# Layer-norm 1 statistics deferred to the next self-attention window on the vector engine, with the pool engine's window reordered to match

A Trainium2 kernel in raw Bass, reviewed for correctness before it was run.

## The reference

~~~python
import numpy as np
import jax
import jax.numpy as jnp
def _softmax(x, axis=-1):
    return jax.nn.softmax(x, axis=axis)
def _gelu(x):
    return jax.nn.gelu(x, approximate=True)
def _silu(x):
    return jax.nn.silu(x)
def _sigmoid(x):
    return jax.nn.sigmoid(x)
def _layernorm(x, axis=-1, eps=1e-05):
    m = jnp.mean(x, axis=axis, keepdims=True)
    v = jnp.var(x, axis=axis, keepdims=True)
    return (x - m) / jnp.sqrt(v + eps)
def _scatter_add(tgt, idx, src, axis=0):
    return tgt.at[idx].add(src)
def _segment_sum(src, seg, n):
    return jax.ops.segment_sum(src, seg, n)
kernel_name = 'mk_decoder_postln_d1_seqx_r4_a7bde1'
def setup_inputs(seed: int=0):
    np.random.seed(seed)
    _w = jnp.asarray
    def _rec_inputs():
        import jax
        import jax.numpy as jnp
        _rk = jax.random.key(seed)
        x = -0.0002928 + 1 * jax.random.normal(jax.random.fold_in(_rk, 1), (16, 100, 256), jnp.float32)
        _lenS = 100 - jax.random.randint(jax.random.fold_in(_rk, 7), (16,), 0, max(1, 100 // 4) + 1, jnp.int32)
        _lenS2 = 361 - jax.random.randint(jax.random.fold_in(_rk, 8), (16,), 0, max(1, 361 // 4) + 1, jnp.int32)
        _ctx_1024P = jax.random.normal(jax.random.fold_in(_rk, 11), (16, 16, 256), jnp.float32)
        _ctx_1024c = jax.random.dirichlet(jax.random.fold_in(_rk, 511), 0.3 * jnp.ones((16,), jnp.float32), (16, 361))
        _ctx_1024t = jnp.einsum('bsk,bkd->bsd', _ctx_1024c, _ctx_1024P)
        _ctx_1024t = _ctx_1024t * jax.lax.rsqrt(jnp.mean(jnp.square(_ctx_1024t)) + 1e-12) * 0.953939
        ctx_1024 = -1.39393e-06 + 0.999914 * (_ctx_1024t + 0.3 * jax.random.normal(jax.random.fold_in(_rk, 611), (16, 361, 256), jnp.float32))
        return (x, ctx_1024)
    x, ctx_1024 = _rec_inputs()
    def _L0_attn_setup():
        import jax, jax.numpy as jnp
        import numpy as np
        H = 8
        SPARSITY = 0.1
        key = jax.random.key(seed)
        ks = jax.random.split(key, 16)
        B, S, D = (2, 512, 256)
        g2 = H * H
        std = 0.02
        inp = {'x': jax.random.normal(ks[0], (B, S, D), dtype=jnp.float32), 'Wq': jax.random.normal(ks[1], (D, D)) * std, 'bq': jnp.zeros((D,)), 'Wk': jax.random.normal(ks[2], (D, D)) * std, 'bk': jnp.zeros((D,)), 'Wv': jax.random.normal(ks[3], (D, D)) * std, 'bv': jnp.zeros((D,)), 'Wo': jax.random.normal(ks[4], (D, D)) * std, 'bo': jnp.zeros((D,)), 'Wd': jax.random.normal(ks[5], (g2, g2)) * std, 'bd': jnp.zeros((g2,)), 'Wg': jax.random.normal(ks[6], (g2, D)) * std, 'bg': jnp.zeros((g2,)), 'Wgp': jax.random.normal(ks[7], (D, g2)) * std, 'bgp': jnp.zeros((D,))}
        return inp
    _L0_attn_all = _L0_attn_setup()
    _L0_attn_in = {k: v for k, v in _L0_attn_all.items() if k in ('Wq', 'bq', 'Wk', 'bk', 'Wv', 'bv', 'Wo', 'bo', 'Wd', 'bd', 'Wg', 'bg', 'Wgp', 'bgp')}
    del _L0_attn_all
    def _L0_xattn_setup():
        import jax, jax.numpy as jnp
        import numpy as np
        MODEL_DIM = 256
        NUM_HEADS = 16
        HEAD_DIM = MODEL_DIM // NUM_HEADS
        SCALE = HEAD_DIM ** (-0.5)
        key = jax.random.key(seed)
        ks = jax.random.split(key, 8)
        B, LQ, LC = (2, 512, 512)
        std = MODEL_DIM ** (-0.5)
        return {'query': jax.random.normal(ks[0], (B, LQ, MODEL_DIM), jnp.float32), 'context': jax.random.normal(ks[1], (B, LC, MODEL_DIM), jnp.float32), 'Wq': jax.random.normal(ks[2], (MODEL_DIM, MODEL_DIM), jnp.float32) * std, 'bq': jnp.zeros((MODEL_DIM,), jnp.float32), 'Wkv': jax.random.normal(ks[3], (MODEL_DIM, 2 * MODEL_DIM), jnp.float32) * std, 'bkv': jnp.zeros((2 * MODEL_DIM,), jnp.float32), 'Wout': jax.random.normal(ks[4], (MODEL_DIM, MODEL_DIM), jnp.float32) * std, 'bout': jnp.zeros((MODEL_DIM,), jnp.float32)}
    _L0_xattn_all = _L0_xattn_setup()
    _L0_xattn_in = {k: v for k, v in _L0_xattn_all.items() if k in ('Wq', 'bq', 'Wkv', 'bkv', 'Wout', 'bout')}
    del _L0_xattn_all
    def _L0_ffn_setup():
        import jax, jax.numpy as jnp
        import numpy as np
        DIM = 256
        def _reference_tuple_inner(x, W_r, W_k, W_v, mu_r, mu_k):
            B, T, C = x.shape
            x_prev = jnp.concatenate([jnp.zeros((B, 1, C), x.dtype), x[:, :-1, :]], axis=1)
            xr = mu_r * x + (1.0 - mu_r) * x_prev
            xk = mu_k * x + (1.0 - mu_k) * x_prev
            r = jax.nn.sigmoid(jnp.einsum('btc,dc->btd', xr, W_r))
            k = jnp.einsum('btc,dc->btd', xk, W_k)
            k_act = jnp.square(jax.nn.relu(k))
            out = r * jnp.einsum('btc,dc->btd', k_act, W_v)
            new_state = x[:, -1, :]
            return (out, new_state)
        key = jax.random.key(seed)
        ks = jax.random.split(key, 6)
        B, T, C = (8, 512, DIM)
        x = jax.random.normal(ks[0], (B, T, C), dtype=jnp.float32)
        s = 1.0 / np.sqrt(C)
        W_r = jax.random.uniform(ks[1], (C, C), jnp.float32, -s, s)
        W_k = jax.random.uniform(ks[2], (C, C), jnp.float32, -s, s)
        W_v = jax.random.uniform(ks[3], (C, C), jnp.float32, -s, s)
        mu_r = jax.random.uniform(ks[4], (C,), jnp.float32)
        mu_k = jax.random.uniform(ks[5], (C,), jnp.float32)
        return {'x': x, 'W_r': W_r, 'W_k': W_k, 'W_v': W_v, 'mu_r': mu_r, 'mu_k': mu_k}
    _L0_ffn_all = _L0_ffn_setup()
    _L0_ffn_in = {k: v for k, v in _L0_ffn_all.items() if k in ('W_r', 'W_k', 'W_v', 'mu_r', 'mu_k')}
    del _L0_ffn_all
    return {'x': x, 'ctx_1024': ctx_1024, 'L0_attn_Wq': _L0_attn_in['Wq'], 'L0_attn_bq': _L0_attn_in['bq'], 'L0_attn_Wk': _L0_attn_in['Wk'], 'L0_attn_bk': _L0_attn_in['bk'], 'L0_attn_Wv': _L0_attn_in['Wv'], 'L0_attn_bv': _L0_attn_in['bv'], 'L0_attn_Wo': _L0_attn_in['Wo'], 'L0_attn_bo': _L0_attn_in['bo'], 'L0_attn_Wd': _L0_attn_in['Wd'], 'L0_attn_bd': _L0_attn_in['bd'], 'L0_attn_Wg': _L0_attn_in['Wg'], 'L0_attn_bg': _L0_attn_in['bg'], 'L0_attn_Wgp': _L0_attn_in['Wgp'], 'L0_attn_bgp': _L0_attn_in['bgp'], 'L0_xattn_Wq': _L0_xattn_in['Wq'], 'L0_xattn_bq': _L0_xattn_in['bq'], 'L0_xattn_Wkv': _L0_xattn_in['Wkv'], 'L0_xattn_bkv': _L0_xattn_in['bkv'], 'L0_xattn_Wout': _L0_xattn_in['Wout'], 'L0_xattn_bout': _L0_xattn_in['bout'], 'L0_ffn_W_r': _L0_ffn_in['W_r'], 'L0_ffn_W_k': _L0_ffn_in['W_k'], 'L0_ffn_W_v': _L0_ffn_in['W_v'], 'L0_ffn_mu_r': _L0_ffn_in['mu_r'], 'L0_ffn_mu_k': _L0_ffn_in['mu_k']}
def reference(x, ctx_1024, L0_attn_Wq, L0_attn_bq, L0_attn_Wk, L0_attn_bk, L0_attn_Wv, L0_attn_bv, L0_attn_Wo, L0_attn_bo, L0_attn_Wd, L0_attn_bd, L0_attn_Wg, L0_attn_bg, L0_attn_Wgp, L0_attn_bgp, L0_xattn_Wq, L0_xattn_bq, L0_xattn_Wkv, L0_xattn_bkv, L0_xattn_Wout, L0_xattn_bout, L0_ffn_W_r, L0_ffn_W_k, L0_ffn_W_v, L0_ffn_mu_r, L0_ffn_mu_k):
    import jax
    import jax.numpy as jnp
    def _L0_attn_ref(x, Wq, bq, Wk, bk, Wv, bv, Wo, bo, Wd, bd, Wg, bg, Wgp, bgp):
        import jax, jax.numpy as jnp
        import numpy as np
        H = 8
        SPARSITY = 0.1
        B, S, D = x.shape
        Dh = D // H
        scale = Dh ** (-0.5)
        k = max(int(S * SPARSITY), 1)
        def heads(W, b):
            return (x @ W.T + b).reshape(B, S, H, Dh).transpose(0, 2, 1, 3)
        Q, K, V = (heads(Wq, bq), heads(Wk, bk), heads(Wv, bv))
        scores = jnp.einsum('bhqd,bhkd->bhqk', Q, K) * scale
        thr = jax.lax.top_k(scores, k)[0][..., k - 1:k]
        masked = jnp.where(scores >= thr, scores, -jnp.inf)
        probs = jax.nn.softmax(masked, axis=-1)
        attn = jnp.einsum('bhqk,bhkd->bhqd', probs, V)
        attn = attn.transpose(0, 2, 1, 3).reshape(B, S, D)
        g2 = H * H
        distilled = (attn.reshape(-1, g2) @ Wd.T + bd).reshape(B, S, D)
        gate = jax.nn.sigmoid(x.mean(axis=1) @ Wg.T + bg)
        gate = (gate @ Wgp.T + bgp)[:, None, :]
        mixed = gate * distilled + (1.0 - gate) * attn
        return mixed @ Wo.T + bo
    def _L0_xattn_ref(query, context, Wq, bq, Wkv, bkv, Wout, bout):
        import jax, jax.numpy as jnp
        import numpy as np
        MODEL_DIM = 256
        NUM_HEADS = 16
        HEAD_DIM = MODEL_DIM // NUM_HEADS
        SCALE = HEAD_DIM ** (-0.5)
        B, LQ, _ = query.shape
        LC = context.shape[1]
        H, D = (NUM_HEADS, HEAD_DIM)
        q = query @ Wq + bq
        kv = context @ Wkv + bkv
        kv = kv.reshape(B, LC, H, D, 2)
        k = jnp.transpose(kv[..., 0], (0, 2, 1, 3))
        v = jnp.transpose(kv[..., 1], (0, 2, 1, 3))
        q = jnp.transpose(q.reshape(B, LQ, H, D), (0, 2, 1, 3))
        scores = jnp.einsum('bhid,bhjd->bhij', q, k) * SCALE
        attn = jax.nn.softmax(scores, axis=-1)
        out = jnp.einsum('bhij,bhjd->bhid', attn, v)
        out = jnp.transpose(out, (0, 2, 1, 3)).reshape(B, LQ, H * D)
        return out @ Wout + bout
    def _L0_ffn_ref(x, W_r, W_k, W_v, mu_r, mu_k):
        import jax, jax.numpy as jnp
        import numpy as np
        DIM = 256
        def _reference_tuple_inner(x, W_r, W_k, W_v, mu_r, mu_k):
            B, T, C = x.shape
            x_prev = jnp.concatenate([jnp.zeros((B, 1, C), x.dtype), x[:, :-1, :]], axis=1)
            xr = mu_r * x + (1.0 - mu_r) * x_prev
            xk = mu_k * x + (1.0 - mu_k) * x_prev
            r = jax.nn.sigmoid(jnp.einsum('btc,dc->btd', xr, W_r))
            k = jnp.einsum('btc,dc->btd', xk, W_k)
            k_act = jnp.square(jax.nn.relu(k))
            out = r * jnp.einsum('btc,dc->btd', k_act, W_v)
            new_state = x[:, -1, :]
            return (out, new_state)
        return _reference_tuple_inner(x, W_r, W_k, W_v, mu_r, mu_k)[0]
    x = _layernorm(x + _L0_attn_ref(x, L0_attn_Wq, L0_attn_bq, L0_attn_Wk, L0_attn_bk, L0_attn_Wv, L0_attn_bv, L0_attn_Wo, L0_attn_bo, L0_attn_Wd, L0_attn_bd, L0_attn_Wg, L0_attn_bg, L0_attn_Wgp, L0_attn_bgp), axis=-1)
    x = _layernorm(x + _L0_xattn_ref(x, ctx_1024, L0_xattn_Wq, L0_xattn_bq, L0_xattn_Wkv, L0_xattn_bkv, L0_xattn_Wout, L0_xattn_bout), axis=-1)
    x = _layernorm(x + _L0_ffn_ref(x, L0_ffn_W_r, L0_ffn_W_k, L0_ffn_W_v, L0_ffn_mu_r, L0_ffn_mu_k), axis=-1)
    return x
_drawn_inputs = setup_inputs
def setup_inputs(seed=0):
    import zlib
    import numpy as np
    out = dict(_drawn_inputs(seed))
    spreads = {'L0_attn_bq': (0.0, 0.432),
     'L0_attn_bk': (0.0, 2.0),
     'L0_attn_bv': (0.0, 0.287),
     'L0_attn_bo': (0.0, 0.1),
     'L0_attn_bd': (0.0, 0.8),
     'L0_attn_bg': (0.0, 0.8),
     'L0_attn_bgp': (0.0, 0.8),
     'L0_xattn_bq': (0.0, 0.402),
     'L0_xattn_bkv': (0.0, 0.1),
     'L0_xattn_bout': (0.0, 0.1)}
    factors = {'L0_attn_Wd': 8.0, 'L0_attn_Wg': 28.433, 'L0_attn_Wgp': 8.0, 'L0_ffn_mu_r': 6.393}
    for name, (base, spread) in spreads.items():
        noise = np.random.default_rng([zlib.crc32(name.encode()), seed]).standard_normal(out[name].shape)
        drawn = base * np.exp(spread * noise) if base else spread * noise
        out[name] = jnp.asarray(drawn.astype(out[name].dtype))
    for name, factor in factors.items():
        out[name] = (out[name] * factor).astype(out[name].dtype)
    return out
~~~

## The kernel before

This version passed the check below.

Parts that the change does not touch are left out, as marked.

~~~python
import concourse.bass as bass
from concourse import mybir
from contextlib import ExitStack
F32 = mybir.dt.float32
F32R = mybir.dt.float32r
ACT = mybir.ActivationFunctionType
ALU = mybir.AluOpType
AX = mybir.AxisListType
B, S, D, SC = 16, 100, 256, 361
P = 128
C = D // P
SCP = SC + 1
H1, DH1 = 8, 32
HC1 = P // DH1
TOPK = max(int(S * 0.1), 1)
GATE = H1 * H1
H2, DH2 = 16, 16
NG = H2 // 2
KC = [(0, 128), (128, 128), (256, SC - 256)]
VW = 32
STACK = 3 + 3
EPS = 1e-5
SCALE1 = float(DH1) ** -0.5
SCALE2 = float(DH2) ** -0.5
QSW = 8 * S + 56
UNITS = 6
NPT = 2
NMX = 3
SLOTS = 6
W_NAMES = ["q1", "k1", "v1", "o1", "q2", "k2", "v2", "o2", "r", "k", "v"]
VEC = {n: i for i, n in enumerate(
    ["bq1_0", "bq1_1", "bk1_0", "bk1_1", "bq2_0", "bq2_1", "bk2_0", "bk2_1",
     "mur_0", "mur_1", "muk_0", "muk_1", "bgp_0", "bgp_1", "bv1_0", "bv1_1", "bd", "bg"])}
NVEC = len(VEC)
ROWS = ["bo1", "bv2", "bo2"]
def decoder_layer(nc, x, xT, ctxT, wpack, vecs, rows, wd, wg, wgp, consts, out):
    es = ExitStack()
    with es:
        def sb(name, shape, dt=F32):
            return es.enter_context(nc.sbuf_tensor(name, shape, dt))
        def sem(name):
            return es.enter_context(nc.semaphore(name))
        def two(make, name, *a):
            return [make(f"{name}{i}", *a) for i in range(2)]
        bank = [es.enter_context(nc.psum_tensor(f"bank{i}", [P, 512], F32)) for i in range(8)]
        w = sb("w", [P, len(W_NAMES), C, D])
        W = {n: w[:, i] for i, n in enumerate(W_NAMES)}
# ... lines 48 to 58 left out
        ROW = {n: rowb[:, i] for i, n in enumerate(ROWS)}
# ... lines 60 to 91 left out
        xbo = two(sb, "xbo", [S, D])
        y1 = sb("y1", [S, D])
        x1b = sb("x1b", [S, D])
        st = sb("st", [S, 6])
# ... lines 96 to 167 left out
        y1_ps, xbo_ok = sem("y1_ps"), sem("xbo_ok")
        ln1, ve1, rstd1 = sem("ln1"), sem("ve1"), sem("rstd1")
        x1T_ps, x1T_sb, x1_kept = sem("x1T_ps"), sem("x1T_sb"), sem("x1_kept")
        ctx_in = two(sem, "ctx_in")
# ... lines 172 to 199 left out
        N_CLEAR = 7
        block = es.enter_context(nc.Block())
        @block.sync
        def _(sp):
# ... lines 204 to 255 left out
            def window(b, par, cur=True, prev=True, prev2=True, nxt=True, nxt3=True):
                reused = not (isinstance(b, int) and b == 0)
                if prev:
                    max_row(b - 1, 1 - par, 1)
# ... lines 260 to 270 left out
            sp.wait_ge(ones_k_ok, 1)
            for t in range(2):
                sp.dma_start(ks[t][96:97].bitcast(F32), ones_k[:].bitcast(F32)).then_inc(ones_in, 16)
            for c in range(C):
                stack(0, 0, c, False)
            load_ctx(2, 0)
            window(0, 0, prev=False, prev2=False)
            window(1, 1, prev2=False)
            window(2, 0)
            window(3, 1)
            with sp.Fori(0, (B - 8) // 2) as i:
                for k in range(2):
                    window(2 * i + 4 + k, k)
            window(B - 4, 0)
            window(B - 3, 1, nxt3=False)
            window(B - 2, 0, nxt3=False)
            window(B - 1, 1, nxt=False, nxt3=False)
            window(B, 0, cur=False, nxt=False, nxt3=False)
            window(B + 1, 1, cur=False, prev=False, nxt=False, nxt3=False)
            sp.wait_ge(out_done[0], 16 * B // 2)
            sp.wait_ge(out_done[1], 16 * B // 2)
        @block.gpsimd
        def _(pool):
            pool.memset(ones_row[:], 1.0).then_inc(ones_ok, 1)
            pool.memset(mhalf[:], -0.5)
            def fetch_x(b, par, first):
                if first:
                    pool.wait_ge(x01_in, 16)
                else:
                    pool.wait_ge(v_ps, b - 1)
                pool.tensor_copy(xTb[par][:], xT_all[:, :, bass.ds(b * S, S)]).then_inc(xTb_ok, 1)
            def prepare_x(b, par, first):
                pool.wait_ge(x_in[par], 16 * (b // 2) + 16 if isinstance(b, int) else 8 * (b - par) + 16)
                if not first:
                    pool.wait_ge(ln1, 4 * (b - 2) + 1)
                pool.wait_ge(rows_ok, 2)
                pool.tensor_tensor(xbo[par][:], xin[par][:], ROW["bo1"][0:S], ALU.add).then_inc(xbo_ok, 1)
                if not first:
                    pool.wait_ge(mix_ok, b - 1)
                pool.wait_ge(gates_ok, 1)
                pool.tensor_copy(gb[par][:], gate_all[:, :, bass.ds(b, 1)].rearrange("p c a -> p (c a)")
                                 ).then_inc(gb_ok, 1)
            def spread_keys(b, first):
                if not first:
                    pool.wait_ge(s_ps, C * b)
                for c in range(C):
                    pool.wait_ge(qk_sb, 2 * C * b + c + 1)
                    pool.tensor_tensor(kbd[:, c], kt[:, c:c + 1, :].broadcast_to([P, HC1, S]),
                                       quad_mask.rearrange("p (j a) -> p j a", a=1).broadcast_to([P, HC1, S]),
                                       ALU.mult).then_inc(kbd_ok, 1)
            def inv_std(n, k, ln, at, ve_s, rstd_s):
                pool.wait_ge(ln, at)
                carry(pool)
                pool.tensor_scalar(ve[k][:], mv[k][:, 1:2], EPS, None, ALU.add).then_inc(ve_s, 1)
                pool.wait_ge(ve_s, n + 1)
                pool.tensor_tensor(rstd[k][:], ve[k][:], mhalf[0:S], ALU.pow).then_inc(rstd_s, 1)
            def normalise(b, par):
                pool.wait_ge(rden1_ok, b + 1)
                for k in range(2):
                    hs = slice(HC1 * k, HC1 * (k + 1))
                    pool.tensor_tensor(p1[par][:, hs], p1[par][:, hs],
                                       rden1[par][:, hs].rearrange("p (h a) -> p h a", a=1).broadcast_to([S, HC1, S]),
                                       ALU.mult).then_inc(pn_ok, 1)
            clears = [0]
            def s_window(b, par, prev=True, prev2=True, nxt2=True, nxt3=True, clear=()):
                if prev:
                    normalise(b - 1, 1 - par)
                if prev2:
                    inv_std(b - 2, 0, ln1, 4 * (b - 2) + 3, ve1, rstd1)
                if prev:
                    prepare_x(b, par, isinstance(b, int) and b < 2)
                for k, (part, value) in enumerate(clear):
                    if k == 0:
                        pool.wait_ge(gb_ok, b + 1)
                    pool.memset(part, value).then_inc(zeroed, 1)
                    clears[0] += 1
                    pool.wait_ge(zeroed, clears[0])
                if nxt2:
                    spread_keys(b + 2, False)
                if nxt3:
                    fetch_x(b + 3, 1 - par, False)
            def ctx_low(b, par, first):
                pool.wait_ge(ctxh_ok, b + 1)
                pool.tensor_tensor(ctxl[:], ctxf[par][:], ctxh[:].bitcast(F32), ALU.subtract).then_inc(ctxl_ok, 1)
            def q_mask(b, first):
                if not first:
                    pool.wait_ge(ql_ok, b)
                    pool.wait_ge(qh_ok, b)
                for c in range(C):
                    last = pool.tensor_tensor(qm[:, c], q2_all[:, c:c + 1, bass.ds(b * S, S)].broadcast_to([P, 2, S]),
                                              pair_mask.rearrange("p (t a) -> p t a", a=1).broadcast_to([P, 2, S]),
                                              ALU.mult)
                last.then_inc(qm_ok, 1)
            def q_low(b):
                pool.wait_ge(qm_ok, b + 1)
                pool.wait_ge(qh_ok, b + 1)
                pool.tensor_tensor(ql[:], qm[:], qh[:].bitcast(F32), ALU.subtract).then_inc(ql_ok, 1)
            fetch_x(0, 0, True)
            fetch_x(1, 1, True)
            pool.wait_ge(qk_in, 48)
            spread_keys(0, True)
            pool.wait_ge(xT_in, 16)
            fetch_x(2, 0, False)
            spread_keys(1, False)
            s_window(0, 0, prev=False, prev2=False)
            prepare_x(0, 0, True)
            s_window(1, 1, prev2=False, clear=[(vx[0][:], 1.0)])
            s_window(2, 0, clear=[(vx[1][:], 1.0)])
            s_window(3, 1, clear=[(x2T[:], 0.0), (qst[0][:].bitcast(F32), 0.0)])
            ctx_low(0, 0, True)
            with pool.Fori(0, (B - 8) // 2) as i:
                for k in range(2):
                    s_window(2 * i + 4 + k, k)
            pool.wait_ge(q2_sb, 2)
            q_mask(0, True)
            s_window(B - 4, 0, clear=[(ks[0][96:128].bitcast(F32), 0.0)])
            s_window(B - 3, 1, nxt3=False, clear=[(ks[1][96:128].bitcast(F32), 0.0)])
            s_window(B - 2, 0, nxt2=False, nxt3=False,
                     clear=[(qst[1][:].bitcast(F32), 0.0)])
            q_low(0)
            q_mask(1, False)
            s_window(B - 1, 1, nxt2=False, nxt3=False)
            def residual2(b, first):
                if not first:
                    pool.wait_ge(ln2, 4 * (b - 1) + 1)
                pool.tensor_tensor(xres[:], x1_all[:, bass.ds(b * D, D)], ROW["bo2"][0:S], ALU.add
                                   ).then_inc(xres_ok, 1)
            def shift(n, first):
                pool.wait_ge(x2T_ok, n + 1)
                if not first:
                    pool.wait_ge(xrk_ok, n)
                pool.tensor_tensor(dx[:], x2T[:, :, 1:1 + S], x2T[:, :, 0:S], ALU.subtract).then_inc(dx_ok, 1)
            def square(n):
                pool.wait_ge(kr_ok, n + 1)
                pool.tensor_tensor(ka[:], kr[:], kr[:], ALU.mult).then_inc(ka_ok, 1)
            def x_window(b, par, prev=True, prev2=True, nxt=True, nxt2=True):
                if prev2:
                    inv_std(b - 2, 1, ln2, 4 * (b - 2) + 3, ve2, rstd2)
                if nxt:
                    q_low(b + 1)
                if prev2:
                    shift(b - 2, isinstance(b, int) and b == 2)
                if prev:
                    residual2(b - 1, isinstance(b, int) and b == 1)
                if prev2:
                    square(b - 2)
# ... lines 417 to 420 left out
            normalise(B - 1, 1)
            inv_std(B - 2, 0, ln1, 4 * (B - 2) + 3, ve1, rstd1)
            ctx_low(1, 1, False)
            inv_std(B - 1, 0, ln1, 4 * (B - 1) + 3, ve1, rstd1)
            x_window(0, 0, prev=False, prev2=False)
            pool.wait_ge(x1_kept, B)
# ... lines 427 to 440 left out
        def _(act):
# ... lines 442 to 499 left out
            def evac_v(b, par):
                act.wait_ge(v_ps, b + 1)
                if not (isinstance(b, int) and b < 2):
                    act.wait_ge(aT_ps, b - 1)
                act.activation(v1[par][:], b_v[0:S, 0:D], ACT.Copy).then_inc(v_sb, 1)
# ... lines 505 to 523 left out
            def s_window(b, par, prev=True, prev2=True, prev3=True, nxt=True, nxt2=True):
                first, prev_first = (isinstance(b, int) and b == n for n in range(2))
                if nxt:
                    evac_scores(b + 1, 1 - par, first)
# ... lines 528 to 603 left out
            def x_window(b, par, cur=True, prev=True, prev2=True, nxt=True):
                prev_first, prev2_first = (isinstance(b, int) and b == n for n in (1, 2))
                if prev:
                    exp2(b - 1, 1, prev_first)
# ... lines 608 to 674 left out
        def _(pe):
# ... lines 676 to 725 left out
            def mix_values(b, par):
                pe.wait_ge(pT_sb, 2 * b + 2)
                pe.wait_ge(v_sb, b + 1)
                if not (isinstance(b, int) and b < 3):
                    pe.wait_ge(x1T_sb, b - 2)
                for h in range(H1):
# ... lines 732 to 741 left out
            def out1(b, first, o=b_y[:, 0:D]):
                pe.wait_ge(mix_ok, b + 1)
                if not first:
                    pe.wait_ge(ln1, 4 * (b - 1) + 1)
                for c in range(C):
                    last = pe.matmul(o[0:S], mixT[:, c], W["o1"][:, c], start=(c == 0), stop=(c == C - 1))
                last.then_inc(y1_ps, 1)
            def turn_x1(b, at):
                pe.wait_ge(ln1, 4 * (b + 1))
                pe.wait_ge(aTb_ok, at)
                for c in range(C):
# ... lines 753 to 785 left out
            def s_window(b, par, prev=True, prev2=True, prev3=True, nxt=True, nxt2=True):
                q = 1 - par
                prev_first = isinstance(b, int) and b == 1
                if nxt:
                    scores(b + 1, False)
# ... lines 791 to 798 left out
                if not nxt:
                    proj_k(0, 1, [(v_sb, B)], b_v)
                if prev3 and nxt:
                    project_q2(b - 3, b_v[:, D:512], [])
                elif prev3:
                    project_q2(b - 3, b_y[:, D:512], [(ln1, 4 * (b - 2) + 1)])
                if prev:
                    mix_values(b - 1, q)
                if nxt2:
                    project_qk(b + 2, par, 1, False)
                if prev:
                    distil(b - 1, prev_first)
                if nxt2 and prev:
                    out1(b - 1, prev_first)
                if nxt2:
# ... lines 814 to 821 left out
                if not nxt:
                    pe.wait_ge(q2_sb, B - 3)
                if prev and not nxt2:
                    out1(b - 1, prev_first)
                if not nxt:
# ... lines 827 to 868 left out
            def t_unit(b, par, u, first=False):
                n = 2 * UNITS * b + u
                gp, (k0, kn) = u // 3, KC[u % 3]
                if u % UNITS == 0:
                    pe.wait_ge(m_in[u // UNITS], 16 * (b + 1))
                if not (first and u < NPT):
                    pe.wait_ge(exp_ok, n - NPT + 1)
                for i in range(2):
# ... lines 877 to 937 left out
            def x_window(b, par, cur=True, prev=True, prev2=True, nxt=True):
                first, prev_first = (isinstance(b, int) and b == n for n in range(2))
                q = 1 - par
                if first:
# ... lines 942 to 946 left out
                if first:
# ... lines 948 to 950 left out
                    turn_probs(B - 1, 1, 1, False)
                    project_q2(B - 3, b_y[:, D:512], [(ln1, 4 * (B - 2) + 1)])
                    mix_values(B - 1, 1)
                    head_max(b, par, 3)
# ... lines 955 to 961 left out
                    head_max(b, par, 6)
                    project_q2(B - 2, b_m[0], [(ln1, 4 * (B - 1) + 1)])
                    head_max(b, par, 7)
                    head_max(b, par, 8)
# ... lines 966 to 1051 left out
                if prev:
                    pv_unit(b - 1, q, 9)
                    pv_unit(b - 1, q, 10)
                    pv_unit(b - 1, q, 11)
                if cur:
                    head_max(b, par, 13)
                if nxt:
                    proj_v(b + 1, 0, [(mrow_ok, 2 * b + 1)])
                if prev:
                    turn_out(b - 1, [(rv_ok, b - 1)] if prev2 else [(q2_sb, B)])
                if cur:
                    head_max(b, par, 14)
                    t_unit(b, par, 0)
                    head_max(b, par, 15)
                if nxt:
                    proj_v(b + 1, 1, [(v2_sb, 3 * (b + 1) + 2)])
                if prev:
                    turn_att(b - 1)
                if cur:
                    t_unit(b, par, 1)
                    t_unit(b, par, 2)
            x_window(0, 0, prev=False, prev2=False)
            x_window(1, 1, prev2=False)
            x_window(2, 0)
            x_window(3, 1)
            with pe.Fori(0, (B - 8) // 2) as i:
                for k in range(2):
                    x_window(2 * i + 4 + k, k)
            x_window(B - 4, 0)
            x_window(B - 3, 1)
            x_window(B - 2, 0)
            x_window(B - 1, 1, nxt=False)
            turn_max(B - 1, 1, 1, [(mrow_ok, 2 * B - 1)])
            out2(B - 2, [])
            pv_unit(B - 1, 1, 0)
            t_unit(B - 1, 1, 3)
            t_unit(B - 1, 1, 4)
            pv_unit(B - 1, 1, 1)
            pv_unit(B - 1, 1, 2)
            t_unit(B - 1, 1, 5)
            for u in range(3, 6):
                pv_unit(B - 1, 1, u)
            turn_x2(B - 2, [])
            t_unit(B - 1, 1, 6)
            for u in range(7, 12):
                t_unit(B - 1, 1, u)
                pv_unit(B - 1, 1, u - 1)
            pv_unit(B - 1, 1, 11)
            ffn_in(B - 2, [])
            turn_out(B - 1, [(mrow_ok, 2 * B)], b_m[1])
            ffn_out(B - 2)
            turn_att(B - 1, b_m[1])
            out2(B - 1, [], b_m[1])
            turn_x2(B - 1, [(rv_ok, B - 1)])
            ffn_in(B - 1, [])
            ffn_out(B - 1)
        @block.vector
        def _(dve):
            def mixed(b, par):
                dve.wait_ge(d_ps, b + 1)
                dve.wait_ge(aTb_ok, b + 1)
                if not (isinstance(b, int) and b == 0):
                    dve.wait_ge(y1_ps, b)
                for c in range(C):
                    last = dve.scalar_tensor_tensor(mixT[:, c], b_d[:, c * S:(c + 1) * S], gb[par][:, c:c + 1],
                                                    aTb[:, c], ALU.mult, ALU.add)
                last.then_inc(mix_ok, 1)
            def stats(n, k, ln, y):
                dve.wait_ge(ln, 4 * n + 1)
                dve.bn_stats(st[:], y[:]).then_inc(ln, 1)
                dve.wait_ge(ln, 4 * n + 2)
                carry(dve)
                dve.bn_aggr(mv[k][:], st[:]).then_inc(ln, 1)
            def norm(n, k, ln, rstd_s, y, dst):
                dve.wait_ge(ln, 4 * n + 3)
                dve.wait_ge(rstd_s, n + 1)
                return dve.tensor_scalar(dst, y[:], mv[k][:, 0:1], rstd[k][:], ALU.subtract, ALU.mult)
            def residual1(b, par, o=b_y[:, 0:D]):
                dve.wait_ge(y1_ps, b + 1)
                dve.wait_ge(xbo_ok, b + 1)
                dve.tensor_tensor(y1[:], o[0:S], xbo[par][:], ALU.add).then_inc(ln1, 1)
                stats(b, 0, ln1, y1)
            def norm1(b):
                if not (isinstance(b, int) and b == 0):
                    dve.wait_ge(x1T_ps, b)
                    dve.wait_ge(x1_kept, b)
                norm(b, 0, ln1, rstd1, y1, x1b[:]).then_inc(ln1, 1)
            def ctx_high(b, par, reuse):
                dve.wait_ge(ctx_in[par], 16 * (b // 2 + 1))
                if reuse:
                    dve.wait_ge(v2_ps, 2 * b)
                dve.tensor_copy(ctxh[:], ctxf[par][:]).then_inc(ctxh_ok, 1)
            def k_low(b, c, o=b_m[1]):
                dve.wait_ge(kh_ok, C * b + c + 1)
                dve.scalar_tensor_tensor(kl[:, c], o[:, 0:SCP], v(f"bk2_{c}"), kh[:, c].bitcast(F32),
                                         ALU.add, ALU.subtract).then_inc(kl_ok, 1)
            def values2(b, par, part, reuse, o=b_m[1]):
                dve.wait_ge(v2_ps, 2 * b + part + 1)
                if reuse:
                    dve.wait_ge(pv_ok, 2 * UNITS * (b - 1))
                for kc in ((0, 1), (2,))[part]:
                    n = KC[kc][1]
                    dve.tensor_tensor(vx[par][0:n, kc, :, 0:DH2],
                                      o[0:n, (kc % 2) * D:(kc % 2 + 1) * D].rearrange("p (h d) -> p h d", d=DH2),
                                      ROW["bv2"][0:n].rearrange("p (h d) -> p h d", d=DH2), ALU.add
                                      ).then_inc(v2_sb, 1)
            def q_high(b, par_prev, first):
                dve.wait_ge(qm_ok, b + 1)
                if not first:
                    for c in range(C):
                        dve.wait_ge(st_in[c][par_prev], 16 * STACK * ((b - 1) // 2 + 1))
                dve.tensor_copy(qh[:], qm[:]).then_inc(qh_ok, 1)
            def s_window(b, par, prev=True, prev2=True, nxt=True):
                first = isinstance(b, int) and b == 0
                q = 1 - par
                for h in range(H1):
                    if h % HC1 == 0:
                        dve.wait_ge(s_ok, C * b + h // HC1 + 1)
                        carry(dve)
                    last = dve.max(top1[:, h], s_sb[par][:, h])
                last.then_inc(top1_ok, 1)
                dve.wait_ge(top1_ok, b + 1)
                if not first:
                    dve.wait_ge(e1_ok, H1 * b)
                dve.tensor_scalar(negm1[:], top1[:, :, 0], -SCALE1, None, ALU.mult).then_inc(negm_ok, 1)
                for h in range(H1):
                    last = dve.match_replace(rest[:, h], top1[:, h], s_sb[par][:, h], -3.0e38)
                last.then_inc(rest_ok, 1)
                dve.wait_ge(rest_ok, b + 1)
                carry(dve)
                for h in range(H1):
                    last = dve.max(top2[:, h], rest[:, h])
                last.then_inc(top2_ok, 1)
                if first:
                    dve.wait_ge(gate_t, 1)
                    dve.tensor_scalar(g1s[:], g1[:], 0.5, 0.5, ALU.mult, ALU.add).then_inc(gate_u, 1)
                if prev2:
                    norm1(b - 2)
                dve.wait_ge(top2_ok, b + 1)
                if not (isinstance(b, int) and b < 2):
                    dve.wait_ge(pT_ps, 2 * (b - 1))
                for h in range(H1):
                    if h % HC1 == 0:
                        dve.wait_ge(e1_ok, H1 * b + h + HC1)
                    last = dve.scalar_tensor_tensor(p1[par][:, h], s_sb[par][:, h],
                                                    top2[:, h, TOPK - 9:TOPK - 8], e1[:, h],
                                                    ALU.is_ge, ALU.mult, accum_out=den1[:, h:h + 1])
                    if prev and h == 1:
                        mixed(b - 1, q)
                last.then_inc(p1_ok, 1)
                dve.wait_ge(p1_ok, b + 1)
                dve.reciprocal(rden1[par][:], den1[:]).then_inc(rden1_ok, 1)
                if prev:
                    residual1(b - 1, q)
            dve.memset(ones_k[:].bitcast(F32), 1.0).then_inc(ones_k_ok, 1)
            dve.wait_ge(qk_in, 48)
            dve.wait_ge(gate_in, 48)
            dve.tensor_tensor(wd_sb[:], wd_sb[:], ident, ALU.subtract).then_inc(wdm_ok, 1)
            dve.wait_ge(x01_in, 16)
            dve.wait_ge(xT_in, 16)
            for c in range(C):
                last = dve.tensor_reduce(xsum[:, c], xT_all[:, c].rearrange("p (b s) -> p b s", s=S), AX.X, ALU.add)
            last.then_inc(xsum_ok, 1)
            s_window(0, 0, prev=False, prev2=False)
            dve.wait_ge(gate_ok, C)
            for c in range(C):
                last = dve.tensor_scalar(gate_all[:, C + c], gate_all[:, c], v("bd"), v(f"bv1_{c}"),
                                         ALU.mult, ALU.add)
            last.then_inc(gates_ok, 1)
            dve.wait_ge(rows_ok, 2)
            s_window(1, 1, prev2=False)
            dve.wait_ge(w_in, 16)
            for hi, src in ((wkh, W["k2"]), (wvh, W["v2"])):
                dve.tensor_copy(hi[:], src).then_inc(wsplit, 1)
            dve.wait_ge(wsplit, 2)
            for hi, lo, src in ((wkh, wkl, W["k2"]), (wvh, wvl, W["v2"])):
                dve.tensor_tensor(lo[:], src, hi[:].bitcast(F32), ALU.subtract).then_inc(wsplit, 1)
            ctx_high(0, 0, False)
            with dve.Fori(0, (B - 4) // 2) as i:
                for k in range(2):
                    s_window(2 * i + 2 + k, k)
            q_high(0, None, True)
            s_window(B - 2, 0)
            k_low(0, 0, b_qk)
            s_window(B - 1, 1, nxt=False)
            def head_max(b, par, h, first):
                n = H2 * b + h
                dve.wait_ge(max_ps, n + 1)
                if h == 0 and not first:
                    dve.wait_ge(mT_ps, 2 * (b - 1))
                dve.tensor_reduce(m2[par][:, h:h + 1], b_max[(h + par) % NMX][0:S, 0:SC], AX.X, ALU.max).then_inc(max_ok, 1)
            def attention(b, o=b_m[0]):
                dve.wait_ge(ot_ps, b + 1)
                ov = o[0:S, :].rearrange("p (h e) -> p h e", e=VW)
                dve.reciprocal(rden2[:], ov[:, :, DH2]).then_inc(rden2_ok, 1)
                dve.wait_ge(rden2_ok, b + 1)
                if not (isinstance(b, int) and b == 0):
                    dve.wait_ge(at_ps, b)
                dve.tensor_tensor(att[:], ov[:, :, 0:DH2],
                                  rden2[:].rearrange("p (h a) -> p h a", a=1).broadcast_to([S, H2, DH2]),
                                  ALU.mult).then_inc(att_ok, 1)
            def residual2(b, o=b_m[0]):
                dve.wait_ge(y2_ps, b + 1)
                dve.wait_ge(xres_ok, b + 1)
                dve.tensor_tensor(y2[:], o[0:S, 0:D], xres[:], ALU.add).then_inc(ln2, 1)
                stats(b, 1, ln2, y2)
            def norm2(b):
                if not (isinstance(b, int) and b == 0):
                    dve.wait_ge(x2T_ps, b)
                norm(b, 1, ln2, rstd2, y2, x2[:]).then_inc(ln2, 1)
            def shift_mix(n):
                dve.wait_ge(dx_ok, n + 1)
                if not (isinstance(n, int) and n == 0):
                    dve.wait_ge(kf_ps, n)
                for c in range(C):
                    dve.scalar_tensor_tensor(xr[:, c], dx[:, c], v(f"mur_{c}"), x2T[:, c, 0:S], ALU.mult, ALU.add)
                    last = dve.scalar_tensor_tensor(xk[:, c], dx[:, c], v(f"muk_{c}"), x2T[:, c, 0:S],
                                                    ALU.mult, ALU.add)
                last.then_inc(xrk_ok, 1)
            def sigmoid_r(n):
                dve.wait_ge(th_ok, n + 1)
                dve.tensor_scalar(sg[:], th[:], 0.5, 0.5, ALU.mult, ALU.add).then_inc(sg_ok, 1)
            def residual3(n):
                dve.wait_ge(f_ps, n + 1)
                dve.wait_ge(sg_ok, n + 1)
                dve.tensor_tensor(y3[:], b_m[0][0:S, 0:D], sg[:], ALU.mult).then_inc(rv_ok, 1)
                dve.wait_ge(rv_ok, n + 1)
                dve.tensor_tensor(y3[:], y3[:], x2[:], ALU.add).then_inc(ln3, 1)
                stats(n, 2, ln3, y3)
            def norm3(n, par):
                if not (isinstance(n, int) and n < 2):
                    dve.wait_ge(out_done[par], 16 * (n // 2))
                norm(n, 2, ln3, rstd3, y3, x3[par][:]).then_inc(ln3, 1)
            def x_window(b, par, cur=True, prev=True, prev2=True, nxt=True, nxt2=True):
                fm = isinstance(b, int) and b < 2
                q = 1 - par
                def heads(*hs):
                    if cur:
                        for h in hs:
                            head_max(b, par, h, fm)
                if prev2:
                    residual2(b - 2)
                heads(0, 1)
                if nxt:
                    q_high(b + 1, par, False)
                if prev2:
                    norm2(b - 2)
                heads(2, 3)
                if nxt:
                    k_low(b + 1, 0)
                heads(4)
                if prev2:
                    shift_mix(b - 2)
                heads(5, 6)
                if nxt:
                    k_low(b + 1, 1)
                heads(7, 8, 9)
                if prev2:
                    sigmoid_r(b - 2)
                heads(10, 11, 12)
                if prev2:
                    residual3(b - 2)
                heads(13)
                if nxt:
                    values2(b + 1, q, 0, not (isinstance(b, int) and b < 1))
                if prev:
                    attention(b - 1)
                heads(14)
                if nxt:
                    values2(b + 1, q, 1, not (isinstance(b, int) and b < 1))
                if nxt2:
                    ctx_high(b + 2, par, True)
                heads(15)
                if prev2:
                    norm3(b - 2, par)
            k_low(0, 1, b_v)
            dve.wait_ge(zeroed, N_CLEAR)
            values2(0, 0, 0, False, b_qk)
            values2(0, 0, 1, False, b_s[0])
            ctx_high(1, 1, True)
            norm1(B - 2)
            for h in range(3):
                head_max(0, 0, h, True)
            q_high(1, 0, False)
            head_max(0, 0, 3, True)
            k_low(1, 0)
            mixed(B - 1, 1)
            for h in range(4, 6):
                head_max(0, 0, h, True)
            residual1(B - 1, 1, b_d[:, D:512])
            k_low(1, 1)
            for h in range(6, 10):
                head_max(0, 0, h, True)
                if h == 6:
                    norm1(B - 1)
            for h in range(10, 14):
                head_max(0, 0, h, True)
            values2(1, 1, 0, True)
            head_max(0, 0, 14, True)
            values2(1, 1, 1, True)
            ctx_high(2, 0, True)
            head_max(0, 0, 15, True)
            x_window(1, 1, prev2=False)
            x_window(2, 0)
            x_window(3, 1)
            with dve.Fori(0, (B - 8) // 2) as i:
                for k in range(2):
                    x_window(2 * i + 4 + k, k)
            x_window(B - 4, 0)
            x_window(B - 3, 1)
            x_window(B - 2, 0, nxt2=False)
            x_window(B - 1, 1, nxt=False, nxt2=False)
            residual2(B - 2)
            norm2(B - 2)
            shift_mix(B - 2)
            attention(B - 1, b_m[1])
            sigmoid_r(B - 2)
            residual3(B - 2)
            residual2(B - 1, b_m[1])
            norm3(B - 2, 0)
            norm2(B - 1)
            shift_mix(B - 1)
            sigmoid_r(B - 1)
            residual3(B - 1)
            norm3(B - 1, 1)
def kernel(**inputs):
    import numpy as np
    import concourse.bacc as bacc
    from concourse.bass_utils import run_bass_kernel_spmd
    a = {k: np.asarray(v_) for k, v_ in inputs.items()}
    def chunks(m):
        return m.reshape(C, P, -1).transpose(1, 0, 2)
    order = np.arange(D).reshape(C, 4, 32).transpose(0, 2, 1).reshape(D)
    wkv = a["L0_xattn_Wkv"].reshape(D, D, 2)
    mats = [a["L0_attn_Wq"].T, a["L0_attn_Wk"].T, a["L0_attn_Wv"].T, a["L0_attn_Wo"].T,
            a["L0_xattn_Wq"][:, order], wkv[:, order, 0], wkv[:, :, 1], a["L0_xattn_Wout"],
            a["L0_ffn_W_r"].T, a["L0_ffn_W_k"].T, a["L0_ffn_W_v"].T]
    wpack = np.stack([chunks(m) for m in mats], axis=1)
    bkv = a["L0_xattn_bkv"].reshape(D, 2)
    cols = [a["L0_attn_bq"], a["L0_attn_bk"], a["L0_xattn_bq"][order], bkv[order, 0],
            a["L0_ffn_mu_r"], a["L0_ffn_mu_k"], a["L0_attn_bgp"], a["L0_attn_bv"]]
    vecs = np.zeros((P, NVEC), np.float32)
    for i, m in enumerate(cols):
        vecs[:, 2 * i:2 * i + 2] = m.reshape(C, P).T
    vecs[:, VEC["bd"]] = np.concatenate([a["L0_attn_bd"]] * (P // GATE))
    vecs[0:GATE, VEC["bg"]] = a["L0_attn_bg"]
    rows = np.concatenate([a["L0_attn_bo"], bkv[:, 1], a["L0_xattn_bout"]]).reshape(1, -1)
    wd = np.zeros((P, P), np.float32)
    for i in range(P // GATE):
        wd[i * GATE:(i + 1) * GATE, i * GATE:(i + 1) * GATE] = a["L0_attn_Wd"].T
    part = np.arange(P)
    consts = np.concatenate([np.eye(P), part[:, None] // DH1 == np.arange(HC1),
                             part[:, None] // (P // 2) == np.arange(2)], axis=1).astype(np.float32)
    xT = a["x"].reshape(B * S, C, P).transpose(2, 1, 0)
    ctxT = np.zeros((B, P, C, SCP), np.float32)
    ctxT[:, :, :, 0:SC] = a["ctx_1024"].reshape(B, SC, C, P).transpose(0, 3, 2, 1)
    arrays = {"x": a["x"], "xT": xT, "ctxT": ctxT, "wpack": wpack, "vecs": vecs, "rows": rows, "wd": wd,
              "wg": chunks(a["L0_attn_Wg"].T), "wgp": a["L0_attn_Wgp"].T, "consts": consts}
    nc = bacc.Bacc("TRN2", target_bir_lowering=False, num_devices=1)
    arrays = {f"in_{k}": np.ascontiguousarray(m) for k, m in arrays.items()}
    args = [nc.dram_tensor(k, m.shape, mybir.dt.from_np(m.dtype), kind="ExternalInput").ap()
            for k, m in arrays.items()]
    out = nc.dram_tensor("out_0", (B, S, D), F32, kind="ExternalOutput").ap()
# ... lines 1415 to 1418 left out
~~~

## The change

The first layer norm's `bn_stats` and `bn_aggr` no longer follow `residual1` at once, where each one stalls on its predecessor. `stats` is split into `moments` and `mean_var`. The next window issues them after the `top1` maxima and after the `match_replace` pass, so they fill completion latency that the vector engine would otherwise wait out. The pool engine now runs `prepare_x` before `inv_std`, because the variance arrives later. The last two batches get explicit calls in the hand-written transition to cross-attention.

~~~diff
--- before.py
+++ after.py
@@ -334,12 +334,11 @@
             clears = [0]
             def s_window(b, par, prev=True, prev2=True, nxt2=True, nxt3=True, clear=()):
                 if prev:
                     normalise(b - 1, 1 - par)
+                    prepare_x(b, par, isinstance(b, int) and b < 2)
                 if prev2:
                     inv_std(b - 2, 0, ln1, 4 * (b - 2) + 3, ve1, rstd1)
-                if prev:
-                    prepare_x(b, par, isinstance(b, int) and b < 2)
                 for k, (part, value) in enumerate(clear):
                     if k == 0:
                         pool.wait_ge(gb_ok, b + 1)
                     pool.memset(part, value).then_inc(zeroed, 1)
@@ -1115,23 +1114,26 @@
                 for c in range(C):
                     last = dve.scalar_tensor_tensor(mixT[:, c], b_d[:, c * S:(c + 1) * S], gb[par][:, c:c + 1],
                                                     aTb[:, c], ALU.mult, ALU.add)
                 last.then_inc(mix_ok, 1)
-            def stats(n, k, ln, y):
+            def moments(n, ln, y):
                 dve.wait_ge(ln, 4 * n + 1)
                 dve.bn_stats(st[:], y[:]).then_inc(ln, 1)
+            def mean_var(n, k, ln):
                 dve.wait_ge(ln, 4 * n + 2)
                 carry(dve)
                 dve.bn_aggr(mv[k][:], st[:]).then_inc(ln, 1)
+            def stats(n, k, ln, y):
+                moments(n, ln, y)
+                mean_var(n, k, ln)
             def norm(n, k, ln, rstd_s, y, dst):
                 dve.wait_ge(ln, 4 * n + 3)
                 dve.wait_ge(rstd_s, n + 1)
                 return dve.tensor_scalar(dst, y[:], mv[k][:, 0:1], rstd[k][:], ALU.subtract, ALU.mult)
             def residual1(b, par, o=b_y[:, 0:D]):
                 dve.wait_ge(y1_ps, b + 1)
                 dve.wait_ge(xbo_ok, b + 1)
                 dve.tensor_tensor(y1[:], o[0:S], xbo[par][:], ALU.add).then_inc(ln1, 1)
-                stats(b, 0, ln1, y1)
             def norm1(b):
                 if not (isinstance(b, int) and b == 0):
                     dve.wait_ge(x1T_ps, b)
                     dve.wait_ge(x1_kept, b)
@@ -1169,15 +1171,19 @@
                         dve.wait_ge(s_ok, C * b + h // HC1 + 1)
                         carry(dve)
                     last = dve.max(top1[:, h], s_sb[par][:, h])
                 last.then_inc(top1_ok, 1)
+                if prev2:
+                    moments(b - 2, ln1, y1)
                 dve.wait_ge(top1_ok, b + 1)
                 if not first:
                     dve.wait_ge(e1_ok, H1 * b)
                 dve.tensor_scalar(negm1[:], top1[:, :, 0], -SCALE1, None, ALU.mult).then_inc(negm_ok, 1)
                 for h in range(H1):
                     last = dve.match_replace(rest[:, h], top1[:, h], s_sb[par][:, h], -3.0e38)
                 last.then_inc(rest_ok, 1)
+                if prev2:
+                    mean_var(b - 2, 0, ln1)
                 dve.wait_ge(rest_ok, b + 1)
                 carry(dve)
                 for h in range(H1):
                     last = dve.max(top2[:, h], rest[:, h])
@@ -1323,9 +1329,11 @@
                     ctx_high(b + 2, par, True)
                 heads(15)
                 if prev2:
                     norm3(b - 2, par)
+            moments(B - 2, ln1, y1)
             k_low(0, 1, b_v)
+            mean_var(B - 2, 0, ln1)
             dve.wait_ge(zeroed, N_CLEAR)
             values2(0, 0, 0, False, b_qk)
             values2(0, 0, 1, False, b_s[0])
             ctx_high(1, 1, True)
@@ -1338,8 +1346,10 @@
             mixed(B - 1, 1)
             for h in range(4, 6):
                 head_max(0, 0, h, True)
             residual1(B - 1, 1, b_d[:, D:512])
+            moments(B - 1, ln1, y1)
+            mean_var(B - 1, 0, ln1)
             k_low(1, 1)
             for h in range(6, 10):
                 head_max(0, 0, h, True)
                 if h == 6:
~~~

## The check

The check is the build for the chip, then a run in the instruction-level simulator with its race detector on. The run must end, and the outputs must be finite and agree with the reference within bounds. The ways it can end:

A. it passes
B. a data race: two accesses to the same memory (SBUF, PSUM or DRAM) that nothing orders, a PSUM bank conflict among them
C. a semaphore race: a wait that different increments can meet, or an increment or clear that is not ordered with a wait and can change what the wait sees
D. deadlock or hang: instructions wait on each other for ever, whether the build finds the cycle, the simulator stops, or the run times out
E. NaN or inf turns up in an output or on the way
F. wrong values: finite, but they differ from the reference by more than the check allows
G. a read of memory that was never written or still holds another tile's data, or an access out of bounds
H. the build refuses the kernel: no space, an operand or instruction that the hardware rules do not allow, or a check of the builder such as low-precision accumulation
I. the chip stops the program with an error

## The review, before the run

**`ln1` counts.** Batch n still makes four increments, all on the vector engine and in the same order: `residual1` to 4n+1, `bn_stats` to 4n+2, `bn_aggr` to 4n+3, `norm1` to 4n+4.
- `residual1` runs in windows 1..15 for n=0..14, then once in the tail for 15.
- `moments`/`mean_var` run in windows 2..15 for n=0..13, then in the tail for 14 and 15. `norm1` does the same.
- Window 1 leaves `ln1` at 1. Window 2 waits for 1, 2 and 3 and raises it to 4, and its `residual1(1)` makes 5.
- No batch is skipped or doubled. Every outside wait (4n+1 in `out1`, `prepare_x` and `project_q2`, 4n+3 in `inv_std`, 4(n+1) in `turn_x1`) still names the same event.

**`y1`, one buffer.** Window b runs `moments(b-2)`, then `norm1(b-2)`, then `residual1(b-1)`. Both readers therefore precede the overwrite. The Trainium skill's page "VectorE: DVE Perf Modes" says a same-engine read-after-write still needs a semaphore. `moments` keeps `wait_ge(ln, 4 * n + 1)`, `mean_var` keeps 4n+2 and `norm` keeps 4n+3.

**`st`, shared by three norms.** No other `bn_stats` falls between a `moments` and its `mean_var`. In the window only `negm1` and `match_replace` intervene, and in the tail only `k_low(0, 1, b_v)`. Norms 2 and 3 start in `x_window(2)`, after both tail calls.

**`mv[0]`, `ve[0]`, `rstd[0]`.** `bn_aggr(b-1)` follows `norm1(b-2)`, which waited on `rstd1`. The pool's read of the old `mv` is therefore complete. The pool's next write of `ve` and `rstd` waits for 4(b-1)+3, which lies beyond 4(b-2)+4, so `norm1(b-2)` has read the old value.

**`xbo` and `gb`.** `prepare_x(b)` no longer runs behind the 4(b-2)+3 wait. It has its own waits: `ln1 >= 4 * (b - 2) + 1` covers `residual1(b-2)` reading `xbo[par]`, and `mix_ok >= b - 1` covers `mixed(b-2)` reading `gb[par]`. Both events lie in vector window b-1. The `clear` code's `gb_ok >= b + 1` is still met by the `prepare_x(b)` ahead of it.

**Deadlock, steady state.**
- Pool `inv_std(b-2)` now needs vector window b past `match_replace`. That needs `s_ok` up to C·b+2 and `e1_ok >= H1 * b`.
- The `e1_ok` value was already awaited in window b-1 (h=4 gives 8(b-1)+8).
- Scores for b use the `kbd` made by `spread_keys(b)` in pool window b-2. Nothing the pool does after `inv_std(b-2)`, namely `spread_keys(b+2)` and `fetch_x(b+3)`, feeds them.
- `norm1(b-2)` waits for `inv_std(b-2)`, which now sits behind `prepare_x(b)`. The visible waits there refer to window b-1 or to start-up.

**Deadlock, tail.** `mean_var(B-2)` sits behind `k_low(0, 1, b_v)`, which needs `kh_ok >= 2`. That key projection could only lean on `inv_std(B-2)` through `norm1(B-2)` or through later pool work. `norm1(B-2)` was already behind this `k_low`, and the next pool step, `ctx_low(1)`, waits for `ctx_high(1)`, also later. The earlier `k_low(0, 0, b_qk)` against `inv_std(B-3)` closes the same way.

**PSUM.** `residual1` still reads `b_y` (or `b_d[:, D:512]` at the end) at the same place and signals with its own increment. No bank access moves. The moved operations touch only SBUF.

**Numerics and operands.** The same instructions run on the same shapes and values. `b-2` was already used symbolically by `norm1`.

**Least trusted place.** `prepare_x(b)` also waits on `x_in[par]`, and the issuer of that load is not shown. A load placed behind work that needs `norm1(b-2)` would now close a cycle. `xin` has two buffers and its slot is free after `prepare_x(b-2)`, so a load that late is unlikely.

Chances: A 0.87, B 0.04, C 0.01, D 0.05, E 0.005, F 0.01, G 0.005, H 0.005, I 0.005.

Forecast: A

## The result

The version failed with a data race.

~~~text
RaceCondition: Serialization hazard (Pool instruction with Q7 core 6 writing SBUF partitions 96-111 then Pool instruction with Q7 core 0 writing SBUF partitions 96-111): the earlier instruction is Pool instruction #129 and engine Pool is only synchronized with Pool instructions through #128 when the current instruction issues; two Q7 cores both reading, or both writing, the same 16 SBUF partitions at the same time can corrupt data and hang the Pool engine (seen on trn2 hardware). Make the Pool engine wait for the earlier instruction's completion before it issues the current one.
Earlier instruction:
I-766 :  PL TensorTensor wait:S[ve1]>=11 out=[dt.float32@rstd_1_set:[[1, 100], [1, 1]]] in=[dt.float32@ve_1_set:[[1, 100], [1, 1]], dt.float32@mhalf_set:[[1, 100], [1, 1]]] op=AluOpType.pow  update:S[rstd1]++1
Current instruction:
I-768 :  PL Memset wait:S[gb_ok]>=13 out=[dt.float32@ks0_set+278016:[[2896, 32], [1, 2896]]] mode=Const constant=0  update:S[zeroed]++1
~~~

## The repair

A later version passed the same check. Against the failing version:

~~~diff
--- before.py
+++ after.py
@@ -330,26 +330,26 @@
                     hs = slice(HC1 * k, HC1 * (k + 1))
                     pool.tensor_tensor(p1[par][:, hs], p1[par][:, hs],
                                        rden1[par][:, hs].rearrange("p (h a) -> p h a", a=1).broadcast_to([S, HC1, S]),
                                        ALU.mult).then_inc(pn_ok, 1)
             clears = [0]
             def s_window(b, par, prev=True, prev2=True, nxt2=True, nxt3=True, clear=()):
                 if prev:
                     normalise(b - 1, 1 - par)
                     prepare_x(b, par, isinstance(b, int) and b < 2)
-                if prev2:
-                    inv_std(b - 2, 0, ln1, 4 * (b - 2) + 3, ve1, rstd1)
                 for k, (part, value) in enumerate(clear):
                     if k == 0:
                         pool.wait_ge(gb_ok, b + 1)
                     pool.memset(part, value).then_inc(zeroed, 1)
                     clears[0] += 1
                     pool.wait_ge(zeroed, clears[0])
+                if prev2:
+                    inv_std(b - 2, 0, ln1, 4 * (b - 2) + 3, ve1, rstd1)
                 if nxt2:
                     spread_keys(b + 2, False)
                 if nxt3:
                     fetch_x(b + 3, 1 - par, False)
             def ctx_low(b, par, first):
                 pool.wait_ge(ctxh_ok, b + 1)
                 pool.tensor_tensor(ctxl[:], ctxf[par][:], ctxh[:].bitcast(F32), ALU.subtract).then_inc(ctxl_ok, 1)
             def q_mask(b, first):
                 if not first:
~~~

## Which parts matter

Each of these was run through the same check:

- only the part of the repair at lines 339 to 340 (from `if prev2:`) of the failing version: deadlocked ("DeadlockException: Deadlock detected! / simulate(): machine quiescent with 8 timeline(s) still parked — deadlock: /   core 0 I-1260: parked on SemWait { wait: SyncWait { sync_type: semaphore, id: 131, ant_name: Some("s_ps"), wait_mode: sem_ge_imm, wait_value: Some(9), wait_reg: None }, receive_overhead_ns: 4 }")
- only the part of the repair at lines 347 to 347 (from `if nxt2:`) of the failing version: failed with a data race ("RaceCondition: Single-core race (core 0) / READ(ve_1) without proper synchronization with prior op WRITE(ve_1) which is Pool instruction #35, but this READ is only synchronized with Pool instructions through #34. / Prior Instruction I-596 :  PL TensorScalarPtr out=[dt.float32@ve_1_set:[[1, 100], [1, 1]]] in=[dt.float32@mv1_set+1:[[2, 100], [1, 1]], 0.00001] op0=AluOpType.add reverse0=False op1=AluOpType.bypass reverse1=False apply_transpose=False is_tensor_scalar_addr=False is_scalar_tensor_tensor=False is_tensor_tensor_scan=False negate_second_output=Fa")

## Why

**The lines.** The failing version moved `prepare_x(b, ...)` ahead of `inv_std(b - 2, ...)` in the pool's `s_window`. The clear loop that follows guards its first memset with `pool.wait_ge(gb_ok, b + 1)`. The pool itself raises `gb_ok`, in the last instruction of `prepare_x`. That wait is therefore a Pool-on-Pool wait, and it covers Pool work only up to the `gb` copy.

**Before the change.** The order was `normalise`, `inv_std`, `prepare_x`, memset. The `gb` copy came after the `pow`. Waiting for it left no earlier Pool instruction in flight.

**After the change.** The order is `gb` copy, the two instructions of `inv_std`, memset. The message's `gb_ok>=13` gives b = 12, which is `s_window(B - 4, 0, clear=[(ks[0][96:128].bitcast(F32), 0.0)])`. Its `ve1>=11` gives n = 10, which is b - 2.
- `prepare_x(12)` raises `gb_ok` to 13.
- `inv_std(10)` issues the add into `ve`. `pool.wait_ge(ve_s, n + 1)` then waits for that add, so the pool is synchronized through #128.
- The `pow` into `rstd` is #129, and nothing on the pool waits for it before the memset.
- The memset's wait for `gb_ok` 13 is met by work older than both.

**Why this memset.** The `pow` writes 100 partitions from 0, so core 6 writes in 96-111. The memset starts at partition 96, and the message gives 96-111 to core 0. Two cores can then write the same 16 partitions, although the tensors differ. The clears in windows 2 and 3 also follow a `pow` (`inv_std(0)` and `inv_std(1)`), but `vx[1][:]` and `x2T[:]` start at partition 0. No message came there, which fits each core meeting only its own partitions. Windows 4 to 11 have no clears. The clear of `ks[1][96:128]` in `s_window(B - 3, ...)` has the same order and start; the failing run shows nothing about it.

**The repair.** `inv_std` moves below the clear loop, and `prepare_x` stays early. The `gb` copy is again the last Pool instruction before the first memset, so `gb_ok >= b + 1` covers everything earlier. After each memset, `pool.wait_ge(zeroed, clears[0])` finishes it before the add in `inv_std` issues. Both sides of the partition-96 memset are ordered by completion, so this cures the fault and does not merely silence the check.

**The parts.** The two hunks are one move, and neither works alone.
- The deletion alone leaves no `inv_std` in these windows. On the vector engine, `norm1(0)` in window 2 waits for `rstd1 >= 1`. The only calls left that raise `rstd1` come after all the pool's self-attention windows. The first of them, `inv_std(B - 2, ...)`, waits for `ln1` at 59, while the vector engine has stopped at 3. The printed wait on `s_ps` would be a consequence further down.
- The insertion alone runs `inv_std` twice for each n from 0 to 13. Each copy raises `ve1`, so the second copy's wait for n + 1 is already met without its own add. Its `pow` can then read `ve` before its own add has finished, which is the reported race. This run shows only that the duplicate is wrong.

**Not the cause.** The vector-side split into `moments` and `mean_var` is unchanged in the version that passed. So is the placing of `prepare_x` before `inv_std`. A smaller repair would be to keep the failing order and wait on `rstd1 >= b - 1` before the first memset (not run).

## On a chip

The tool message says that two Q7 cores writing the same 16 partitions at once can corrupt data and hang the Pool engine, and that this was seen on trn2 hardware. The Trainium skill's "GPSIMD Engine Reference" supports the missing order: a core starts the next Pool instruction when its own share is done, while other cores may still be writing. That this particular `pow` and memset would overlap in time on a chip is shown by nothing above.

## The review in hindsight

The miss is in this sentence: "The `clear` code's `gb_ok >= b + 1` is still met by the `prepare_x(b)` ahead of it." The value was checked, and that part is true. What was assumed is that a wait which can be met still guards what it guarded before. The move put two Pool instructions between the increment and the memset, so the wait became too early.

The code gave the clue. The pool waits for a semaphore that, in the lines shown, the pool itself raises, so the wait orders Pool work against Pool work. The question to ask was which Pool instruction is the last before the memset: the `pow` in `inv_std`, whose `rstd_s` increment the pool does not wait for before the memset. The second clue was the start partition: `ks[0][96:128]` against tiles that start at 0.

The review traced the `inv_std` move against the vector engine and for deadlock, but did not ask which Pool instructions are still ordered with the memset. The page on GPSIMD says consecutive Pool instructions are no barrier between cores. Its fixed map of cores to partitions would not by itself have shown core 0 at partition 96; the message does. The other conclusions on counts, buffers and deadlock agree with the repaired version, which keeps those parts and passes.

## What to carry to other kernels

When instructions on one engine are reordered, look at every wait that engine makes on its own semaphore and ask which instructions the wait covered before and which it covers now; being met is not enough. On GPSIMD, compare the start partition of each instruction with those of the earlier ones that no completion wait covers yet. If they differ, check whether two cores could both read, or both write, the same 16 partitions; if so, make the engine wait for the earlier instruction's completion, even when the two use different tensors. Equal start partitions do not by themselves show that no wait is needed.
